# A change to a kernel

A Trainium2 kernel in raw Bass. Each change is traced through the code before it is run; then its result is given, and at the end why.

## The inputs

From the reference program:

~~~python
kernel_name = 'mk_adaln_ffn_d2_seqx_r4_a1afc7'
~~~

The reference program's inputs, by name, type and shape:

~~~text
x: float32 [32, 64, 1024]
cond_128: float32 [32, 128]
fside_S_0: float32 [64]
L0_cond_weight: float32 [64, 16, 9]
L0_cond_c_weight: float32 [64, 128]
L0_ffn_weight: float32 [1024, 1024]
L0_ffn_bias: float32 [1024]
L0_ffn_lora_A: float32 [3, 16, 1024]
L0_ffn_lora_B: float32 [3, 1024, 16]
L0_ffn_lora_start_indices: int32 [4]
L1_cond_W0: float32 [128, 128]
L1_cond_b0: float32 [128]
L1_cond_W1: float32 [128, 128]
L1_cond_b1: float32 [128]
L1_cond_W2: float32 [128, 8]
L1_cond_b2: float32 [8]
L1_cond_weight: float32 [8, 64, 64, 1]
L1_cond_bias_k: float32 [8, 64]
L1_ffn_A: float32 [64, 16, 1024]
L1_ffn_B: float32 [64, 1024, 16]
L1_ffn_Wr: float32 [64, 1024]
~~~

## The kernel

This version passes the check below. Parts that the changes do not touch are left out, as marked.

~~~python
from contextlib import ExitStack
import concourse.bass as bass
from concourse import mybir
# ... lines 4 to 9 stand in the diff
P = 128
NB, C, L = 32, 64, 1024
GROUPS = 4
GB = NB // GROUPS
NT = GB * C // P
TOK = NT * P
CG, CI, TAPS = 4, 16, 9
PH = 8
Q = L // PH
NCH = L // P
HALF = 512
KR_E, RANK, TOPK = 64, 16, 16
LORA = 3 * 16
FIRST = (("ident", 128), ("cond", 32), ("c_weight", 64), ("fside", 1), ("frow", 64), ("b0", 1), ("b1", 1), ("w2", 8), ("b2", 8))
LATER = (("mix_b", 64), ("batch_row", 32), ("adapter", 1), ("one", 1), ("mix_w", 512))
LORA_LO = 64
LORA_M = LORA_LO + LORA
# ... lines 27 to 45 left out
def adaln_ffn_kernel(nc, conv_x, x, taps, pieces, first_consts, hidden_w, later_consts, lora_a, lora_b,
                     starts, wr, expand, spread, out):
    with ExitStack() as ctx:
        def sb(name, shape, dt=F32):
            return ctx.enter_context(nc.sbuf_tensor(name, shape, dt))
        def sem(name):
            return ctx.enter_context(nc.semaphore(name))
# ... lines 53 to 55 left out
        x1 = sb("x1", [P, NT, L])
# ... lines 57 to 62 left out
        partial = sb("partial", [P, 2, HALF])
        toep = sb("toep", [P, CG, 2, P])
        ones = sb("ones", [P, P])
        cond_bc = sb("cond_bc", [P, GB, C])
        mixb_bc = sb("mixb_bc", [P, GB, C])
        agg = sb("agg", [P, NT, C])
# ... lines 69 to 76 stand in the diff
        lora_s2 = sb("lora_s2", [P, TOK], F32R)
        lora_mask = sb("lora_mask", [P, NB])
        top = sb("top", [P, NT, 16])
        left = sb("left", [P, 2, NT, KR_E])
        expd = sb("expd", [P, NT, KR_E])
        gate = sb("gate", [P, NT, KR_E])
        stat = sb("stat", [P, 3, NT])
# ... lines 84 to 88 left out
        hid = sb("hid", [P, 2, NB])
        ctx_t = sb("ctx_t", [P, GB])
        biases = sb("biases", [NB, 2, C])
        att = sb("att", [NB, 3, KC])
        attstat = sb("attstat", [NB, 3])
        att_t = sb("att_t", [P, NB])
        att_pair = sb("att_pair", [P, NB // 2, KC])
        def columns(tile, names, name):
            at = 0
            for n, w in names:
                if n == name:
                    return tile[:, at:at + w]
                at += w
        ident, cond_t, cw_t, fs, frow, b0s, b1s, w2s, b2s = (columns(consts1, FIRST, n) for n, _ in FIRST)
# ... lines 103 to 108 stand in the diff
        w1s = gate[:, 2:4, :].rearrange("p t e -> p (t e)")
        hidden_stage = gate[:, :, :].rearrange("p t e -> p (t e)")
        att_diag = expd[:, :, :].rearrange("p t e -> p (t e)").rearrange("p (b k) -> p b k", k=KC)
        reached = left[:, 0, 0:2, :].rearrange("p t e -> p (t e)").rearrange("p (n b) -> p n b", b=NB)
        count = left[:, 0, 2, :].rearrange("p (n b) -> p n b", b=NB)
        lora_b_stage = x1[:, 1, :]
        diag = x1[0:C, 2, 0:GB * C].rearrange("p (b c) -> p b c", b=GB)
        banks = [ctx.enter_context(nc.psum_tensor(f"bank{i}", [P, HALF], F32)) for i in range(8)]
# ... lines 117 to 119 left out
        s_later = sem("s_later")
        s_starts = sem("s_starts")
        s_lora_a = sem("s_lora_a")
        s_lora_b = sem("s_lora_b")
        s_wr = sem("s_wr")
        s_ones = sem("s_ones")
# ... lines 126 to 129 left out
        s_p_att = sem("s_p_att")
# ... lines 131 to 136 left out
        s_const_hi = sem("s_const_hi")
# ... lines 138 to 140 left out
        s_adapter = sem("s_adapter")
        s_const_lo = sem("s_const_lo")
# ... lines 143 to 165 left out
        s_conv = sem("s_conv")
        s_lora_h = sem("s_lora_h")
# ... lines 168 to 173 stand in the diff
        s_mix = sem("s_mix")
        s_item = sem("s_item")
# ... lines 176 to 186 left out
        s_gate_hi = sem("s_gate_hi")
        s_gates_out = sem("s_gates_out")
# ... lines 189 to 194 stand in the diff
        def step_used(eng, g, n):
            if n < 14:
# ... lines 197 to 240 left out
        def _(sp):
            def load_raw(r, piece):
                sp.dma_start(raw[:, r % RAWS, :], pieces[piece]).then_inc(s_raw[r % RAWS], 16)
# ... lines 244 to 246 left out
            def load_x(g, th, h):
                cols = slice(h * HALF, (h + 1) * HALF)
# ... lines 249 to 254 left out
            def store(g, t, h, read):
                sp.wait_ge(s_o, g * 22 + read)
                cols = slice(h * HALF, (h + 1) * HALF)
# ... lines 258 to 265 left out
            def cond_bias(g):
                sp.wait_ge(s_item, g * ITEMS + CONV0 + GB)
# ... lines 268 to 270 left out
            def mix_bias(g):
                sp.wait_ge(s_item, g * ITEMS + MIX0 + NCH)
# ... lines 273 to 275 left out
            def first_raw(n):
                sp.dma_start(raw_first(n), pieces[n]).then_inc(s_raw[n % 3], 16)
            def load_weights(unit, i):
                piece = (0, 0, 16, 16)[unit] + (0, 4, 2, 6)[i] + unit % 2
                sp.dma_start(raw_weights(unit, i), pieces[piece]).then_inc(s_comb_in[i], 16)
            def keep_weights(unit, step):
                i = (0, 1, 3, 2)[step]
                at = (0, 0, 8, 8)[unit] + 2 * step + unit % 2
                sp.wait_ge(s_comb_lo, 4 * unit + step + 1)
                sp.dma_start(kept[at, 0], kept_hi(unit, i).bitcast(F32)).then_inc(s_comb[i], 16)
                sp.dma_start(kept[at, 1], kept_lo(unit, i).bitcast(F32)).then_inc(s_comb[i], 16)
# ... lines 287 to 294 left out
            sp.dma_start(hidden_stage, hidden_w).then_inc(s_hidden_w, 16)
# ... lines 296 to 299 left out
            sp.dma_start(starts_i[:, :], starts.to_broadcast([P, 4])).then_inc(s_starts, 16)
            first_raw(1)
            sp.dma_start(consts2[:, :], later_consts).then_inc(s_later, 16)
            sp.dma_start(lora_a_raw, lora_a).then_inc(s_lora_a, 16)
            first_raw(2)
            sp.dma_start(lora_b_stage, lora_b).then_inc(s_lora_b, 16)
            sp.dma_start(wr_raw, wr).then_inc(s_wr, 16)
            def first_group():
# ... lines 308 to 314 left out
                next_raw(4)
                sp.wait_ge(s_lo, CONV0 + GB)
# ... lines 317 to 323 stand in the diff
                    for th in range(2):
                        load_x(0, th, h)
                next_raw(6)
                next_raw(7)
                sp.wait_ge(s_out_ctx, 16)
# ... lines 329 to 333 left out
                for i in range(4):
                    sp.wait_ge(s_comb_in[i], 16)
# ... lines 336 to 351 left out
                for i in range(4):
                    sp.wait_ge(s_comb_in[i], 32)
# ... lines 354 to 379 left out
            def group(g, last):
# ... lines 381 to 421 left out
                if g == 1:
                    for i in range(4):
                        sp.wait_ge(s_comb[i], 32 * 4)
# ... lines 425 to 458 left out
            for i in range(4):
                sp.wait_ge(s_stored[i], 32 * GROUPS)
        @block.gpsimd
# ... lines 462 to 471 stand in the diff
                    nonlocal step
                    ins.then_inc(s_adapter, 1)
                    step += 1
                    if wait:
                        pool.wait_ge(s_adapter, step)
                pool.wait_ge(s_later, 16)
                pool.wait_ge(s_starts, 16)
                then(pool.tensor_copy(starts_f[:, :], starts_i[:, :]))
                for n in range(4):
                    then(pool.tensor_scalar(reached[:, n, :], brow, starts_f[:, n:n + 1], None, ALU.is_ge), n == 3)
                low, high, least = count[:, 0, :], count[:, 1, :], lora_mask[:, :]
                then(pool.tensor_scalar(low, reached[:, 0, :], -1.0, 2.0, ALU.mult, ALU.add))
                then(pool.tensor_tensor(low, low, reached[:, 1, :], ALU.mult))
                then(pool.tensor_tensor(low, low, reached[:, 0, :], ALU.add))
                then(pool.tensor_tensor(high, reached[:, 3, :], low, ALU.subtract), False)
                then(pool.tensor_scalar(least, reached[:, 2, :], 3.0, None, ALU.mult))
# ... lines 488 to 494 stand in the diff
                for k in range(KC):
                    weight = att_pair[:, at, k:k + 1].to_broadcast([P, NT, C])
                    matrix = mixw[:, k:k + 1, :].to_broadcast([P, NT, C])
                    if k == 0:
                        pool.tensor_tensor(agg[:, :, :], weight, matrix, ALU.mult).then_inc(s_agg, 1)
                    else:
                        pool.tensor_tensor(agg_part[:, :, :], weight, matrix, ALU.mult).then_inc(s_agg, 1)
                        pool.wait_ge(s_agg, step + 2 * k)
                        pool.tensor_tensor(agg[:, :, :], agg[:, :, :], agg_part[:, :, :], ALU.add).then_inc(s_agg, 1)
                        pool.wait_ge(s_agg, step + 2 * k + 1)
            def onto_diagonal():
                for b in range(2):
# ... lines 507 to 522 stand in the diff
        def _(act):
            load_taps(act, 0)
            load_taps(act, 2)
            act.dma_start(consts1[:, :], first_consts).then_inc(s_first, 16)
            def split_raw(g, n):
                r = RAW_AT[n]
                raw_landed(act, g, r)
                act.activation(piece_hi[:, n % SLOTS, :], raw[:, r % RAWS, :], ACT.Copy).then_inc(s_piece_hi, 1)
            def split_hi(g, item, to, of):
                act.wait_ge(s_item, g * ITEMS + item + 1)
                act.activation(to, of, ACT.Copy).then_inc(s_hi, 1)
            def conv_hi(g, b):
                split_hi(g, CONV0 + b, u_conv(u_hi, b), u_conv(work, b))
            def sums_hi(g, at):
                for i, done in ((S1, 1), (S2, 3), (S4, 4), (S3, 4)):
                    act.wait_ge(s_sum, g * 8 - 8 + at + done)
                    of = (quarter(1, 1), quarter(0, 0), quarter(1, 0), quarter(0, 1))[i]
                    act.activation(sum_part(v_hi, i), of, ACT.Copy).then_inc(s_sum_hi, 1)
            def first_product(g, stage, to):
# ... lines 542 to 545 left out
                for s in range(2):
                    won(act, g, stage, 0, s)
# ... lines 548 to 556 stand in the diff
            def gates_exp(g):
                act.wait_ge(s_topk, 7 * g + 3)
                for t in range(NT):
                    act.activation(expd[:, t, :], left[:, 1, t, :], ACT.Exp,
                                   bias=stat[:, 0, t:t + 1]).then_inc(s_exp, 1)
            def gates_out(g, bank):
                act.wait_ge(s_gate_t, g + 1)
                act.activation(gate_t, banks[bank][0:KR_E, :], ACT.Copy).then_inc(s_gate_hi, 1)
                act.wait_ge(s_gate_hi, g + 1)
                act.dma_start(gates, gate_t).then_inc(s_gates_out, 16)
            def spread_gates(c):
                rows = gates[c * 8:(c + 1) * 8, None, :].to_broadcast([8, RANK, TOK])
                act.dma_start(gate_x[:, c % GATES, :], rows).then_inc(s_gate_x[c % GATES], 16)
# ... lines 570 to 573 left out
            def combined_hi(unit, step):
                i = (0, 1, 3, 2)[step]
                act.wait_ge(s_comb_sum, 4 * unit + step + 1)
                act.activation(kept_hi(unit, i), raw_weights(unit, i), ACT.Copy).then_inc(s_comb_hi, 1)
            def first_group():
                def hidden(n):
# ... lines 580 to 582 left out
                    act.activation(hid[:, n, :], banks[0][:, 0:NB], ACT.Gelu, bias=(b0s, b1s)[n]).then_inc(s_hid, 1)
                def spread_first():
                    act.wait_ge(s_p_ctx_bc, 1)
                    act.activation(cond_bc[:, :, :].rearrange("p b c -> p (b c)"), banks[1][:, :],
                                   ACT.Copy).then_inc(s_ctx_bc, 1)
                def biases_out(n, ready, step, done):
                    act.wait_ge(ready, step)
                    act.dma_start(spread[n:n + 1, :].rearrange("a (b c) -> (a b) c", c=C), biases[:, n, :]).then_inc(done, 16)
                def mix_bias():
                    act.wait_ge(s_out_mixb, 16)
                    act.dma_start(mixb_bc[:, :, :].rearrange("p b c -> p (b c)"),
                                  spread[1:2, 0:GB * C].to_broadcast([P, GB * C])).then_inc(s_mixb_bc, 16)
                def logits_exp():
                    act.wait_ge(s_att, 1)
# ... lines 597 to 608 stand in the diff
                    if n >= SLOTS:
                        piece_used(act, n - SLOTS)
                    act.activation(piece_hi[:, n % SLOTS, :], raw_first(n), ACT.Copy).then_inc(s_piece_hi, 1)
                hidden(0)
                spread_first()
                for b in range(GB):
# ... lines 615 to 621 left out
                    if b == 4:
                        split_first(1)
# ... lines 624 to 630 stand in the diff
                split_first(4)
# ... lines 632 to 637 stand in the diff
                    combined_hi(0, step)
                split_first(7)
# ... lines 640 to 681 left out
            def group(g, last):
# ... lines 683 to 688 left out
                        act.wait_ge(s_conv, g * GB + 1)
                        split_raw(g, 3)
# ... lines 691 to 696 stand in the diff
                next_split(15)
                for i, c in enumerate(CHUNKS):
# ... lines 699 to 731 left out
            first_group()
            for g in range(1, GROUPS):
# ... lines 734 to 740 stand in the diff
                dve.tensor_tensor(piece_lo[:, n % SLOTS, :], raw[:, r % RAWS, :],
                                  piece_hi[:, n % SLOTS, :].bitcast(F32), ALU.subtract).then_inc(s_piece_lo, 1)
            def split_lo(g, item, to, of, hi):
                dve.wait_ge(s_hi, g * ITEMS + item + 1)
                dve.tensor_tensor(to, of, hi, ALU.subtract).then_inc(s_lo, 1)
            def conv_item(b, bank):
                bias = cond_bc[:, b:b + 1, :].rearrange("p a (g o) -> p (a g) o", g=CG)
                dve.tensor_tensor(u_conv(work, b),
                                  banks[bank][:, :].rearrange("p (g j o) -> p g j o", g=CG, j=PH),
                                  bias[:, :, None, :].to_broadcast([P, CG, PH, CI]), ALU.add).then_inc(s_item, 1)
            def conv_lo(g, b):
                split_lo(g, CONV0 + b, u_conv(u_lo, b), u_conv(work, b), u_conv(u_hi, b).bitcast(F32))
            def masked(g, bank):
                dve.wait_ge(s_lora_h, g + 1)
                mask = lora_mask[0:LORA_M, bass.ds(g * GB, GB)]
                dve.tensor_tensor(lora_h[0:LORA_M, :].rearrange("p (b c) -> p b c", b=GB),
# ... lines 757 to 766 stand in the diff
            def add_partial(bank, s, done):
                dve.tensor_tensor(partial[:, s, :], partial[:, s, :], banks[bank][:, :], ALU.add).then_inc(done, 1)
            def mix_item(g, i, c, bank):
                dve.wait_ge(s_mix, g * NCH + i + 1)
                dve.tensor_tensor(work[:, c, :], banks[bank][:, :], mixb_bc[:, :, :].rearrange("p b c -> p (b c)"),
                                  ALU.add).then_inc(s_item, 1)
            def mix_lo(g, i, c):
                split_lo(g, MIX0 + i, v_lo[:, c, :], work[:, c, :], v_hi[:, c, :].bitcast(F32))
            def choose(g, bank):
                dve.wait_ge(s_score_n, g + 1)
                scores = left[:, 1, :, :]
                dve.tensor_reduce(scores.rearrange("p t e -> p (t e)"),
                                  banks[bank][:, :].rearrange("p (t a e) -> p t e a", t=NT, a=2), AX_X,
                                  ALU.add).then_inc(s_topk, 1)
# ... lines 781 to 786 left out
                dve.tensor_scalar(stat[:, 0, :], top[:, :, 0:1].rearrange("p t a -> p (t a)"), -1.0, None,
                                  ALU.mult).then_inc(s_topk, 1)
# ... lines 789 to 805 left out
                for t in range(NT):
                    last = dve.scalar_tensor_tensor(out=expd[:, t, :], in0=left[:, 1, t, :], scalar=NEG,
                                                    in1=expd[:, t, :], op0=ALU.is_equal, op1=ALU.mult,
                                                    accum_out=stat[:, 1, t:t + 1])
                last.then_inc(s_topk, 1)
                dve.wait_ge(s_topk, 7 * g + 7)
                dve.reciprocal(stat[:, 2, :], stat[:, 1, :]).then_inc(s_recip, 1)
                dve.wait_ge(s_recip, g + 1)
                for t in range(NT):
                    dve.tensor_scalar(gate[:, t, :], expd[:, t, :], stat[:, 2, t:t + 1], 2.0, ALU.mult,
                                      ALU.mult).then_inc(s_gate, 1)
            def gated(g, c, bank):
                dve.wait_ge(s_h, g * NCH + c + 1)
                dve.wait_ge(s_gate_x[c % GATES], g * (16 * NCH // GATES) + 16 * (c // GATES + 1))
                dve.tensor_tensor(work[:, c, :], banks[bank][:, :], gate_x[:, c % GATES, :], ALU.mult).then_inc(s_item, 1)
            def gated_lo(g, c):
                split_lo(g, H0 + c, u_lo[:, c, :], work[:, c, :], u_hi[:, c, :].bitcast(F32))
            def combine(unit, part=None):
                b11, b12, b21, b22 = (raw_weights(unit, i) for i in range(4))
                if part != 1:
                    for i in range(4):
                        dve.wait_ge(s_comb_in[i], 16 * (unit + 1))
                    dve.tensor_tensor(b11, b12, b11, ALU.subtract).then_inc(s_comb_sum, 1)
                    dve.tensor_tensor(b12, b22, b12, ALU.subtract).then_inc(s_comb_sum, 1)
# ... lines 830 to 832 left out
                dve.tensor_tensor(b22, b22, b11, ALU.subtract).then_inc(s_comb_sum, 1)
                dve.wait_ge(s_comb_sum, 4 * unit + 3)
                dve.tensor_tensor(b21, b21, b22, ALU.subtract).then_inc(s_comb_sum, 1)
            def combined_lo(unit, step):
                i = (0, 1, 3, 2)[step]
                dve.wait_ge(s_comb_hi, 4 * unit + step + 1)
                dve.tensor_tensor(kept_lo(unit, i), raw_weights(unit, i), kept_hi(unit, i).bitcast(F32),
                                  ALU.subtract).then_inc(s_comb_lo, 1)
            def first_group():
                def context():
                    dve.wait_ge(s_first, 16)
                    dve.wait_ge(s_p_ctx, 1)
                    dve.tensor_scalar(ctx_t[0:C, :], banks[3][0:C, 0:GB], fs[0:C], None, ALU.add).then_inc(s_ctx, 1)
                    dve.wait_ge(s_ctx, 1)
                    dve.tensor_tensor(diag, ident[0:C, None, 0:C].to_broadcast([C, GB, C]),
                                      ctx_t[0:C, :, None].to_broadcast([C, GB, C]), ALU.mult).then_inc(s_ctx, 1)
# ... lines 849 to 854 stand in the diff
                def softmax():
                    dve.wait_ge(s_att_exp, 1)
                    dve.reciprocal(attstat[:, 2:3], attstat[:, 1:2]).then_inc(s_att, 1)
                    dve.wait_ge(s_att, 2)
                    dve.tensor_scalar(att[:, 1, :], att[:, 0, :], attstat[:, 2:3], None, ALU.mult).then_inc(s_att, 1)
                    dve.wait_ge(s_att, 3)
                    dve.tensor_tensor(att_diag[0:NB], ident[0:NB, 0:NB, None].to_broadcast([NB, NB, KC]),
                                      att[:, 1, None, :].to_broadcast([NB, NB, KC]), ALU.mult).then_inc(s_mixb, 1)
                def mix_weights():
                    dve.wait_ge(s_p_att, 1)
                    dve.tensor_copy(att_t[0:KC, :], banks[6][0:KC, 0:NB]).then_inc(s_mixb, 1)
                    dve.wait_ge(s_p_att, 2)
                    both = banks[5][:, 0:NB * KC].rearrange("p (t b k) -> p t b k", b=2, k=KC)
                    dve.tensor_copy(att_pair[0:C], both[0:C, :, 0, :])
                    dve.tensor_copy(att_pair[C:P], both[C:P, :, 1, :]).then_inc(s_att, 1)
                def mix_bias():
# ... lines 871 to 877 stand in the diff
                    dve.tensor_tensor(to, of, hi.bitcast(F32), ALU.subtract).then_inc(s_const_lo, 1)
                def split_first(n):
                    dve.wait_ge(s_piece_hi, n + 1)
                    dve.tensor_tensor(piece_lo[:, n % SLOTS, :], raw_first(n),
                                      piece_hi[:, n % SLOTS, :].bitcast(F32), ALU.subtract).then_inc(s_piece_lo, 1)
                for b in range(GB):
# ... lines 884 to 888 left out
                    conv_item(b, 4 + b % 4)
                    if b:
# ... lines 891 to 896 stand in the diff
                        softmax_max()
                    if b == 6:
# ... lines 899 to 904 left out
                mix_weights()
                const_lo(1)
# ... lines 907 to 913 stand in the diff
                lora_rest(0)
                combine(0, 1)
# ... lines 916 to 920 left out
                for h in range(2):
                    for t in range(NT):
                        dve.wait_ge(s_x[2 * (t // 2) + h], 16)
                        dve.wait_ge(s_ffn, h * NT + t + 1)
                        add(banks[4 * h + t][:, :], t, h, s_f)
# ... lines 926 to 984 left out
            def group(g, last):
# ... lines 986 to 993 left out
                def sum_lo(at, i):
                    done = (1, 2, 4, 3)[i]
                    dve.wait_ge(s_sum_hi, g * 8 - 8 + at + done)
                    of = (quarter(1, 1), quarter(0, 0), quarter(1, 0), quarter(0, 1))[i]
# ... lines 998 to 1160 left out
        def _(pe):
            pe.wait_ge(s_ones, 1)
            for _ in range(WARM_UP):
                pe.matmul(banks[7][:, 0:P], ones[:, :], ones[:, :], start=True, stop=True)
            def product(to, left_hi, left_lo, right_hi, right_lo, first, last):
                pe.matmul(to, left_hi, right_hi, start=first, stop=False)
                pe.matmul(to, left_hi, right_lo, start=False, stop=False)
                return pe.matmul(to, left_lo, right_hi, start=False, stop=last)
            def split_done(g, item):
                pe.wait_ge(s_lo, g * ITEMS + item + 1)
            def columns_piece(n, c):
                return (piece_hi[:, n % SLOTS, c * HALF:(c + 1) * HALF], piece_lo[:, n % SLOTS, c * HALF:(c + 1) * HALF])
            def conv(b, bank, cg):
                for h in range(2):
                    mm = pe.matmul(banks[bank][:, cg * P:(cg + 1) * P], conv_in[:, b, cg, h:h + Q],
                                   toep[:, cg, 1 - h, :], start=(h == 0), stop=(h == 1))
                return mm
            def lora_first(g, bank):
                for k in range(NCH):
                    for part in (u_hi, u_lo):
# ... lines 1181 to 1191 stand in the diff
                    mm = pe.matmul(banks[bank][:, t * P:(t + 1) * P], x1[:, t, c * P:(c + 1) * P],
                                   blockdiag[:, t, :], start=True, stop=True)
                mm.then_inc(s_mix, 1)
            def score(g, i, c, bank):
                split_done(g, MIX0 + i)
                pe.matmul(banks[bank][:, :], wr_r[:, c, :], v_hi[:, c, :], start=(i == 0), stop=False)
                mm = pe.matmul(banks[bank][:, :], wr_r[:, c, :], v_lo[:, c, :], start=False, stop=(i == NCH - 1))
                if i == NCH - 1:
                    mm.then_inc(s_score, 1)
            def h_part(c, n, bank, ks, order):
                for k in ks:
                    cols = slice(k * P, (k + 1) * P)
                    mm = product(banks[bank][:, :], piece_hi[:, n % SLOTS, cols], piece_lo[:, n % SLOTS, cols],
# ... lines 1205 to 1218 left out
            def first_group():
                def context():
                    pe.wait_ge(s_first, 16)
                    pe.matmul(banks[3][0:C, 0:GB], cw_t, cond_t[:, 0:GB], start=True, stop=True).then_inc(s_p_ctx, 1)
# ... lines 1223 to 1239 left out
                def mix_weights():
                    pe.wait_ge(s_mixb, 1)
                    pe.wait_ge(s_item, CONV0 + 7)
                    pe.transpose(banks[6][0:KC, 0:NB], att[:, 1, :], ident[0:NB, 0:NB]).then_inc(s_p_att, 1)
                    pe.matmul(banks[5][:, 0:NB * KC], ones[0:NB, :], att_diag[0:NB].rearrange("p b k -> p (b k)"),
                              start=True, stop=True).then_inc(s_p_att, 1)
                def mix_bias():
                    pe.wait_ge(s_mixb, 2)
                    pe.wait_ge(s_later, 16)
                    pe.wait_ge(s_item, CONV0 + 5)
                    pe.matmul(banks[4][0:NB, 0:C], att_t[0:KC, :], mixb[0:KC, :], start=True, stop=True).then_inc(s_p_att, 1)
                def piece_ready(n):
                    pe.wait_ge(s_piece_lo, n + 1)
                def ffn_piece(n):
                    h, j = n // 4, n % 4
                    piece_ready(n)
# ... lines 1256 to 1261 stand in the diff
                                         u_lo[:, k, t * P:(t + 1) * P], *columns_piece(n, c), k == 0, False)
# ... lines 1263 to 1276 stand in the diff
                        piece_ready(8 + c)
                        if c == 7:
# ... lines 1279 to 1312 left out
                pe.wait_ge(s_const_lo, 1)
                lora_first(0, 4)
                ffn_piece(3)
                pe.wait_ge(s_lora_masked, 1)
                for n in range(4, 8):
                    ffn_piece(n)
                for i in range(NCH + LAG):
                    if i < NCH:
                        if i == 0:
                            pe.wait_ge(s_bd, 2)
# ... lines 1323 to 1357 left out
            def group(g):
# ... lines 1359 to 1399 left out
                split_done(g, CONV0 + 7)
                pe.wait_ge(s_o, g * 22)
# ... lines 1402 to 1429 stand in the diff
                    if c >= 6 and ks[0] == 0:
                        pe.wait_ge(s_item, g * ITEMS + H0 + c - 5)
                    h_part(c, 14 + c, H_BANKS[c], ks, CHUNKS if c == 0 else range(NCH))
                for i in range(NCH + LAG):
                    if i < NCH:
                        if i == 0:
                            pe.wait_ge(s_bd, 2 * g + 2)
# ... lines 1437 to 1476 left out
def kernel(x, cond_128, fside_S_0, L0_cond_weight, L0_cond_c_weight, L0_ffn_weight, L0_ffn_bias,
# ... lines 1478 to 1492 left out
    rows = np.arange(P)
    adapter = (rows % LORA_LO) // RANK
    def side_by_side(names, parts):
        for (name, width), part in zip(names, parts, strict=True):
# ... lines 1497 to 1533 left out
~~~

## The check

Each version is built for the chip and then run in the instruction-level simulator with its race detector on. The run must end, and the outputs must be finite and agree with the reference within bounds. A version can fail by a data race, a semaphore race, a deadlock, NaN or inf, wrong values, a read of memory that it has not written, or a refusal by the build. The simulator fills memory that was never written with NaN and refuses most reads of bytes that still belong to an earlier tile.

## Change 1, to the kernel above

~~~diff
--- before.py
+++ after.py
@@ -4,6 +4,7 @@
 F32 = mybir.dt.float32
 F32R = mybir.dt.float32r
 I32 = mybir.dt.int32
+U32 = mybir.dt.uint32
 ALU = mybir.AluOpType
 ACT = mybir.ActivationFunctionType
 AX_X = mybir.AxisListType.X
@@ -69,8 +70,8 @@
         agg_part = sb("agg_part", [P, NT, C])
         blockdiag = sb("blockdiag", [P, NT, P])
         lora_a_r = sb("lora_a_r", [P, PH, LORA_M], F32R)
-        lora_m1 = sb("lora_m1", [P, L], F32R)
-        lora_m2 = sb("lora_m2", [P, L], F32R)
+        lora_m = sb("lora_m", [P, 4, HALF], F32R)
+        lora_row = sb("lora_row", [P, NB // 2], U32)
         wr_r = sb("wr_r", [P, NCH, P], F32R)
         small = sb("small", [P, TOK])
         lora_s1 = sb("lora_s1", [P, TOK], F32R)
@@ -103,6 +104,9 @@
         mixb, brow, acol, ecol, mixw = (columns(consts2, LATER, n) for n, _ in LATER)
         mixw = mixw.rearrange("p (k c) -> p k c", c=C)
         lora_h, score_t, gate_t = small, small, small[0:KR_E, :]
+        place = ones[:, :]
+        place_r = place.bitcast(F32R)
+        lora_m1, lora_m2 = (lora_m[:, 2 * n:2 * n + 2, :].rearrange("p s n -> p (s n)") for n in range(2))
         lora_a_raw = small[:, 0:PH * LORA].rearrange("p (k m) -> p k m", m=LORA)
         wr_raw = blockdiag[:, :, :].rearrange("p t n -> p (t n)").rearrange("p (k m) -> p k m", m=KR_E)
         w0s = gate[:, 0:2, :].rearrange("p t e -> p (t e)")
@@ -168,6 +172,13 @@
         s_lora_masked = sem("s_lora_masked")
         s_lora_s = sem("s_lora_s")
         s_lora_lo = sem("s_lora_lo")
+        s_lora_rest = sem("s_lora_rest")
+        s_lora_placed = sem("s_lora_placed")
+        s_lora_rows = sem("s_lora_rows")
+        s_gather = [sem(f"s_gather{slot}") for slot in range(4)]
+        s_row = sem("s_row")
+        s_rows = sem("s_rows")
+        s_place = sem("s_place")
         s_ffn = sem("s_ffn")
         s_fin = sem("s_fin")
         s_bd = sem("s_bd")
@@ -189,6 +200,7 @@
         s_gate_x = [sem(f"s_gate_x{n}") for n in range(GATES)]
         s_h = sem("s_h")
         gates = nc.dram_tensor("gates", (KR_E, TOK), F32, kind="Internal").ap()
+        lora_rows = nc.dram_tensor("lora_rows", (2, 160, HALF), F32, kind="Internal").ap()
         kept = nc.dram_tensor("kept", (16, 2, P, L), F32, kind="Internal").ap()
         def raw_landed(eng, g, r):
             eng.wait_ge(s_raw[r % RAWS], g * (16 * 10) + 16 * (r // RAWS - 1))
@@ -317,7 +329,7 @@
                 for i in range(4):
                     load_weights(0, i)
                 next_raw(5)
-                sp.wait_ge(s_const_hi, 4)
+                sp.wait_ge(s_const_hi, 3)
                 sp.wait_ge(s_const_lo, 3)
                 sp.wait_ge(s_p_ctx_bc, 1)
                 for h in range(2):
@@ -462,10 +474,7 @@
         def _(pool):
             pool.memset(ones[:, :], 1.0).then_inc(s_ones, 1)
             pool.memset(lora_a_r[:, :, :].bitcast(F32), 0.0).then_inc(s_ones, 1)
-            pool.memset(lora_s2[:, :].bitcast(F32), 0.0).then_inc(s_ones, 1)
-            pool.wait_ge(s_ones, 3)
-            pool.memset(lora_s2[96:P, :].bitcast(F32), 1.0).then_inc(s_ones, 1)
-            pool.wait_ge(s_ones, 4)
+            pool.memset(lora_s1[:, :].bitcast(F32), 0.0).then_inc(s_ones, 1)
             def adapters():
                 step = 0
                 def then(ins, wait=True):
@@ -488,7 +497,64 @@
                 then(pool.tensor_tensor(high, high, reached[:, 2, :], ALU.mult))
                 then(pool.tensor_tensor(high, high, least, ALU.add))
                 then(pool.tensor_tensor(high, high, low, ALU.add))
-                then(pool.tensor_scalar(lora_mask[:, :], high, 2.0, acol, ALU.subtract, ALU.is_equal))
+                then(pool.tensor_scalar(lora_mask[:, :], high, 2.0, acol, ALU.subtract, ALU.is_equal), False)
+                least_row, quarter_row, row = (stat[:, 1, n:n + 1] for n in range(3))
+                then(pool.tensor_scalar(low, high, 2.0, 0.0, ALU.subtract, ALU.max), False)
+                then(pool.tensor_scalar(least_row, acol, 3.0, 2.0, ALU.is_ge, ALU.mult), False)
+                then(pool.tensor_scalar(quarter_row, acol, 2.0, 32.0, ALU.is_ge, ALU.mult))
+                pool.wait_ge(s_row, 1)
+                then(pool.tensor_tensor(row, quarter_row, stat[:, 0, 0:1], ALU.add), False)
+                then(pool.tensor_scalar(low, low, least_row, 48.0, ALU.max, ALU.mult))
+                then(pool.tensor_scalar(low, low, row, None, ALU.add))
+                for b in range(2):
+                    rows = slice(b * C, (b + 1) * C)
+                    then(pool.tensor_copy(lora_row[rows, :], low[rows, :].rearrange("p (t b) -> p t b", b=2)[:, :, b]))
+            def placement():
+                first, second = agg_part[:, 0, 0:RANK], agg_part[:, 0, RANK:2 * RANK]
+                halves = place_r[:, :].rearrange("p (b j) -> p b j", b=2)
+                pool.wait_ge(s_p_att, 2)
+                pool.memset(place[:, :], 0.0).then_inc(s_place, 1)
+                pool.tensor_tensor(first, ident[:, 0:RANK], ident[:, RANK:2 * RANK], ALU.add).then_inc(s_place, 1)
+                pool.tensor_tensor(second, ident[:, LORA_LO:LORA_LO + RANK],
+                                   ident[:, LORA_LO + RANK:LORA_LO + 2 * RANK], ALU.add).then_inc(s_place, 1)
+                pool.wait_ge(s_place, 3)
+                for n in range(2):
+                    pool.tensor_tensor(halves[:, :, n * RANK:(n + 1) * RANK],
+                                       first[:, None, :].to_broadcast([P, 2, RANK]),
+                                       ident[:, None, 2 * RANK:3 * RANK].to_broadcast([P, 2, RANK]),
+                                       ALU.add).then_inc(s_place, 1)
+                pool.tensor_tensor(halves[:, :, 2 * RANK:3 * RANK], second[:, None, :].to_broadcast([P, 2, RANK]),
+                                   ident[:, None, LORA_LO + 2 * RANK:LORA_M].to_broadcast([P, 2, RANK]),
+                                   ALU.add).then_inc(s_place, 1)
+                pool.tensor_copy(halves[:, :, LORA:LORA + 2],
+                                 ident[:, None, LORA:LORA + 1].to_broadcast([P, 2, 2])).then_inc(s_place, 1)
+                pool.wait_ge(s_place, 7)
+            def store_rows():
+                pool.wait_ge(s_const_hi, 2)
+                pool.wait_ge(s_const_lo, 2)
+                for h in range(2):
+                    cols = slice(h * HALF, (h + 1) * HALF)
+                    by_adapter = lora_rows[h, 0:3 * LORA, :].rearrange("(a j) n -> a j n", a=3)
+                    for part, rows in ((0, lora_m1[0:LORA, cols]), (1, lora_m2[LORA_LO:LORA_M, cols]),
+                                       (2, lora_m1[0:LORA, cols])):
+                        pool.dma_start(by_adapter[:, part * RANK:(part + 1) * RANK, :],
+                                       rows.bitcast(F32)).then_inc(s_rows, 16)
+                    pool.dma_start(lora_rows[h, 3 * LORA:3 * LORA + 1, :],
+                                   lora_m1[LORA:LORA + 1, cols].bitcast(F32)).then_inc(s_rows, 16)
+                    pool.dma_start(lora_rows[h, 3 * LORA + 1:3 * LORA + 2, :],
+                                   lora_m2[LORA_M:LORA_M + 1, cols].bitcast(F32)).then_inc(s_rows, 16)
+                    pool.dma_start(lora_rows[h, 3 * LORA + 2:3 * LORA + RANK, :],
+                                   lora_m1[LORA + 1:LORA + RANK - 1, cols].bitcast(F32)).then_inc(s_rows, 16)
+                pool.wait_ge(s_rows, 16 * 12)
+            def gather(g, h, t, slot):
+                at = g * NT + t
+                pool.indirect_dma_start(lora_m[:, slot, :].bitcast(F32), None,
+                                        lora_rows.rearrange("h r n -> (h r) n"),
+                                        bass.IndirectOffsetOnAxis(ap=lora_row[:, at:at + 1], axis=0),
+                                        element_offset=h * 160 * HALF).then_inc(s_gather[slot], 16)
+            def gathered(count):
+                for slot in range(4):
+                    pool.wait_ge(s_gather[slot], 16 * count)
             def mix_weights(g):
                 at = slice(g * NT, (g + 1) * NT)
                 step = g * (2 * KC - 1)
@@ -507,16 +573,35 @@
                     rows = slice(b * C, (b + 1) * C)
                     pool.tensor_copy(blockdiag[rows, :, rows], agg[rows, :, :]).then_inc(s_bd, 1)
             adapters()
+            store_rows()
+            for t in range(NT):
+                gather(0, 0, t, (t + 2) % 4)
+            gathered(1)
+            placement()
             pool.wait_ge(s_att, 4)
             mix_weights(0)
             pool.wait_ge(s_const_lo, 3)
             pool.memset(blockdiag[:, :, :], 0.0).then_inc(s_ones, 1)
-            pool.wait_ge(s_ones, 5)
+            pool.wait_ge(s_ones, 4)
             for g in range(GROUPS):
                 pool.wait_ge(s_conv, g * GB + 1)
                 onto_diagonal()
+                if g == 0:
+                    pool.wait_ge(s_ffn, 4)
+                    for t in range(NT):
+                        gather(0, 1, t, t)
+                    pool.wait_ge(s_ffn, 8)
+                else:
+                    for pair in range(2):
+                        pool.wait_ge(s_ffn, g * 8 + 2 * pair + 2)
+                        for s in range(2):
+                            gather(g, 1 - pair, 2 + s, 2 * pair + s)
                 if g < GROUPS - 1:
-                    pool.wait_ge(s_ffn, g * 8 + 1)
+                    for pair in range(2):
+                        pool.wait_ge(s_ffn, g * 8 + 2 * pair + 6)
+                        for s in range(2):
+                            gather(g + 1, 1 - pair, s, 2 * pair + s)
+                    gathered(2 * g + 3)
                     pool.wait_ge(s_bd, 2 * g + 2)
                     mix_weights(g + 1)
         @block.scalar
@@ -548,9 +633,15 @@
                     act.activation(partial[:, s, :], banks[to[s]][:, :], ACT.Copy).then_inc(s_partial, 1)
             def lora_parts(g):
                 act.wait_ge(s_lora_masked, g + 1)
-                act.activation(lora_s1[0:LORA_M, :], lora_h[0:LORA_M, :], ACT.Identity,
-                               bias=ecol[0:LORA_M, 0:1]).then_inc(s_lora_s, 1)
-                act.activation(lora_s2[LORA_LO:LORA_M, :], lora_h[0:LORA, :], ACT.Copy).then_inc(s_lora_s, 1)
+                act.activation(lora_s2[0:LORA_LO, :], lora_h[0:LORA_LO, :], ACT.Identity,
+                               bias=ecol[0:LORA_LO, 0:1]).then_inc(s_lora_s, 1)
+            def lora_placed(g, bank):
+                act.wait_ge(s_lora_placed, g + 1)
+                for b in range(2):
+                    rows = slice(b * C, (b + 1) * C)
+                    of = banks[bank][rows, :].rearrange("p (t b c) -> p t b c", b=2, c=C)[:, :, b, :]
+                    act.activation(lora_s1[rows, :].rearrange("p (t b c) -> p t b c", b=2, c=C)[:, :, b, :], of,
+                                   ACT.Copy).then_inc(s_lora_rows, 1)
             def score_out(g, bank):
                 act.wait_ge(s_score, g + 1)
                 act.activation(score_t[:, :], banks[bank][:, :], ACT.Copy).then_inc(s_score_t, 1)
@@ -597,12 +688,11 @@
                     act.activation(att[:, 0, :], banks[2][0:NB, 0:KC], ACT.Exp, bias=attstat[:, 0:1],
                                    accum_out=attstat[:, 1:2]).then_inc(s_att_exp, 1)
                 def const_hi(n):
-                    if n != 2:
-                        act.wait_ge((s_lora_a, s_lora_b, None, s_wr)[n], 16)
+                    act.wait_ge((s_lora_a, s_lora_b, s_wr)[n], 16)
                     if n == 0:
-                        act.wait_ge(s_ones, 4)
-                    to, of = ((lora_a_r[:, :, 0:LORA], lora_a_raw), (lora_m1[:, :], lora_b_stage),
-                              (lora_m2[0:LORA_LO, :], x1[0:LORA_LO, 1, :]), (wr_r[:, :, 0:KR_E], wr_raw))[n]
+                        act.wait_ge(s_ones, 3)
+                    to, of = ((lora_a_r[:, :, 0:LORA], lora_a_raw), (lora_m1, lora_b_stage),
+                              (wr_r[:, :, 0:KR_E], wr_raw))[n]
                     act.activation(to, of, ACT.Copy).then_inc(s_const_hi, 1)
                 def split_first(n):
                     act.wait_ge(s_raw[n % 3], 16 * (n // 3 + 1))
@@ -624,7 +714,7 @@
                     if b == 5:
                         const_hi(0)
                         logits_exp()
-                for n in range(1, 4):
+                for n in range(1, 3):
                     const_hi(n)
                 split_first(2)
                 split_first(3)
@@ -632,6 +722,7 @@
                 biases_out(1, s_mixb, 3, s_out_mixb)
                 mix_bias()
                 lora_parts(0)
+                lora_placed(0, 5)
                 split_first(5)
                 split_first(6)
                 for step in range(4):
@@ -691,6 +782,7 @@
                 first_product(g, 0, (4, 5))
                 sums_hi(g, 0)
                 lora_parts(g)
+                lora_placed(g, 0)
                 next_split(8)
                 next_split(9)
                 next_split(14)
@@ -734,7 +826,7 @@
                 group(g, g == GROUPS - 1)
         @block.vector
         def _(dve):
-            dve.wait_ge(s_ones, 4)
+            dve.wait_ge(s_ones, 3)
             def split_raw(g, n):
                 r = RAW_AT[n]
                 dve.wait_ge(s_piece_hi, g * RAWS_G + (5 + r))
@@ -757,10 +849,14 @@
                                   banks[bank][0:LORA_M, :].rearrange("p (b c) -> p b c", b=GB),
                                   mask[:, :, None].to_broadcast([LORA_M, GB, C]), ALU.mult).then_inc(s_lora_masked, 1)
             def lora_rest(g):
-                dve.wait_ge(s_lora_s, 2 * g + 1)
+                dve.wait_ge(s_lora_s, g + 1)
                 dve.wait_ge(s_lora_masked, g + 1)
-                dve.tensor_tensor(lora_s2[0:LORA, :], lora_h[0:LORA, :], lora_s1[0:LORA, :].bitcast(F32),
-                                  ALU.subtract).then_inc(s_lora_lo, 1)
+                rest = left[LORA_LO:LORA_M].rearrange("p a t e -> p (a t e)")
+                dve.tensor_tensor(rest, lora_h[0:LORA, :], lora_s2[0:LORA, :].bitcast(F32),
+                                  ALU.subtract).then_inc(s_lora_rest, 1)
+                dve.wait_ge(s_lora_rest, g + 1)
+                dve.tensor_tensor(lora_s2[LORA_LO:LORA_M, :], lora_h[LORA_LO:LORA_M, :], rest,
+                                  ALU.add).then_inc(s_lora_lo, 1)
             def add(of, t, h, done):
                 half = x1[:, t, h * HALF:(h + 1) * HALF]
                 dve.tensor_tensor(half, half, of, ALU.add).then_inc(done, 1)
@@ -849,6 +945,12 @@
                 def rest_of_context():
                     dve.wait_ge(s_p_ctx, 2)
                     dve.tensor_copy(biases[:, 0, :], banks[2][0:NB, 0:C]).then_inc(s_ctx, 1)
+                def row_numbers():
+                    dve.wait_ge(s_later, 16)
+                    dve.scalar_tensor_tensor(out=left[:, 1, 0:2, :].rearrange("p t e -> p (t e)").rearrange(
+                        "p (n b) -> p n b", b=NB), in0=ident.rearrange("p (n b) -> p n b", b=NB), scalar=1.0,
+                        in1=brow[:, None, :].to_broadcast([P, P // NB, NB]), op0=ALU.mult, op1=ALU.mult,
+                        accum_out=stat[:, 0, 0:1]).then_inc(s_row, 1)
                 def softmax_max():
                     dve.wait_ge(s_p_logit, 1)
                     dve.tensor_reduce(attstat[:, 0:1], banks[2][0:NB, 0:KC], AX_X, ALU.max, negate=True).then_inc(s_att, 1)
@@ -871,7 +973,7 @@
                     dve.wait_ge(s_p_att, 3)
                     dve.tensor_copy(biases[:, 1, :], banks[4][0:NB, 0:C]).then_inc(s_mixb, 1)
                 def const_lo(n):
-                    dve.wait_ge(s_const_hi, (1, 2, 4)[n])
+                    dve.wait_ge(s_const_hi, n + 1)
                     to, of, hi = ((lora_a_r[:, :, LORA_LO:LORA_M], lora_a_raw, lora_a_r[:, :, 0:LORA]),
                                   (lora_m2[LORA_LO:P, :], x1[LORA_LO:P, 1, :], lora_m1[LORA_LO:P, :]),
                                   (wr_r[:, :, KR_E:P], wr_raw, wr_r[:, :, 0:KR_E]))[n]
@@ -891,6 +993,7 @@
                         conv_lo(0, b - 1)
                     if b == 1:
                         rest_of_context()
+                        row_numbers()
                     if b == 4:
                         split_first(0)
                     if b == 5:
@@ -907,7 +1010,7 @@
                 const_lo(2)
                 split_first(3)
                 mix_bias()
-                dve.wait_ge(s_adapter, 14)
+                dve.wait_ge(s_adapter, 22)
                 split_first(4)
                 combine(0, 0)
                 masked(0, 4)
@@ -1181,11 +1284,13 @@
                         mm = pe.matmul(banks[bank][0:LORA_M, :], lora_a_r[:, k, :], part[:, k, :],
                                        start=(k == 0 and part is u_hi), stop=(k == NCH - 1 and part is u_lo))
                 mm.then_inc(s_lora_h, 1)
-            def lora_second(h, t, bank, start):
-                pe.matmul(banks[bank][:, :], lora_s1[0:LORA_M, t * P:(t + 1) * P],
-                          lora_m1[0:LORA_M, h * HALF:(h + 1) * HALF], start=start, stop=False)
-                pe.matmul(banks[bank][:, :], lora_s2[0:LORA_M + 1, t * P:(t + 1) * P],
-                          lora_m2[0:LORA_M + 1, h * HALF:(h + 1) * HALF], start=False,
+            def lora_place(g, bank):
+                pe.wait_ge(s_lora_lo, g + 1)
+                pe.matmul(banks[bank][:, :], place_r[0:LORA_M, :], lora_s2[0:LORA_M, :], start=True,
+                          stop=True).then_inc(s_lora_placed, 1)
+            def lora_second(gathered, t, slot, bank, start):
+                pe.wait_ge(s_gather[slot], gathered)
+                pe.matmul(banks[bank][:, :], lora_s1[:, t * P:(t + 1) * P], lora_m[:, slot, :], start=start,
                           stop=True).then_inc(s_ffn, 1)
             def mix(c, bank):
                 for t in range(NT):
@@ -1256,6 +1361,9 @@
                     for t in range(NT):
                         if n == 0:
                             split_done(0, CONV0 + 2 * t + 1)
+                        if n == 3 and t == NT - 1:
+                            pe.wait_ge(s_place, 7)
+                            lora_place(0, 5)
                         for c in range(2):
                             k = 2 * j + c
                             mm = product(banks[4 * h + t][:, :], u_hi[:, k, t * P:(t + 1) * P],
@@ -1263,14 +1371,11 @@
                         if t == NT - 1:
                             mm.then_inc(s_piece_used, 1)
                         if n == 7:
-                            lora_second(1, t, 4 + t, False)
+                            lora_second(32, t, t, 4 + t, False)
                     if n == 3:
-                        pe.wait_ge(s_lora_s, 2)
-                        pe.wait_ge(s_lora_lo, 1)
-                        pe.wait_ge(s_const_hi, 3)
-                        pe.wait_ge(s_const_lo, 2)
+                        pe.wait_ge(s_lora_rows, 2)
                         for t in range(NT):
-                            lora_second(0, t, t, False)
+                            lora_second(16, t, (t + 2) % 4, t, False)
                 order = tuple(range(NCH))
                 def h_of(c, ks):
                     if ks[0] == 0:
@@ -1402,28 +1507,27 @@
                 lora_first(g, 0)
                 sum_ready(1)
                 winograd(4, (2, 3), v_hi, v_lo, sum_of(S1), True)
+                lora_place(g, 0)
                 sum_ready(2)
                 pe.wait_ge(s_partial, g * 4 - 2)
                 winograd(6, (4, 5), v_hi, v_lo, sum_of(S2), True)
                 sum_ready(3)
-                pe.wait_ge(s_lora_masked, g + 1)
+                pe.wait_ge(s_lora_rows, 2 * g + 2)
                 winograd(8, (1, 0), v_hi, v_lo, sum_of(S4), False)
-                pe.wait_ge(s_lora_s, 2 * g + 2)
-                pe.wait_ge(s_lora_lo, g + 1)
-                for s in range(2):
-                    lora_second(1, s, 1 - s, False)
+                for s in range(2):
+                    lora_second(g * 32 + 16, s, s, 1 - s, False)
                 sum_ready(4)
                 pe.wait_ge(s_f, g * 24 + 6)
                 winograd(10, (2, 3), v_hi, v_lo, sum_of(S3), True)
                 for s in range(2):
-                    lora_second(0, s, 6 + s, False)
+                    lora_second(g * 32 + 16, s, 2 + s, 6 + s, False)
                 pe.wait_ge(s_f, g * 24 + 8)
                 for s in range(2):
-                    lora_second(1, 2 + s, 4 + s, True)
+                    lora_second(g * 32 + 32, 2 + s, s, 4 + s, True)
                 pe.wait_ge(s_f, g * 24 + 12)
                 winograd(12, (1, 0), u_hi, u_lo, block_of(1, 1), False)
                 for s in range(2):
-                    lora_second(0, 2 + s, 1 - s, False)
+                    lora_second(g * 32 + 32, 2 + s, 2 + s, 1 - s, False)
                 def h_of(c, ks):
                     if ks[0] == 0 and c:
                         raw_ready(14 + c)
~~~

### Trace

1. The hunks, in order.
- `U32` is added. `lora_m1`/`lora_m2` give way to `lora_m` [P, 4, HALF] and `lora_row` [P, 16] U32.
- `place`/`place_r` alias `ones`. `lora_m1` is slots 0-1 of `lora_m` and `lora_m2` is slots 2-3.
- New semaphores: `s_lora_rest`, `s_lora_placed`, `s_lora_rows`, `s_gather[4]`, `s_row`, `s_rows`, `s_place`. New DRAM tensor `lora_rows` (2, 160, 512).
- SP: the `s_const_hi` wait goes from 4 to 3.
- Pool: the memsets change, `adapters` gains index arithmetic, and `placement`, `store_rows`, `gather`, `gathered` and new `s_ffn` waits are added.
- ACT: `lora_parts` is one op, `lora_placed` is new, `const_hi` has three items.
- DVE: `s_ones` 3, `lora_rest` in two ops through `left`, `row_numbers`, `const_lo` wait n+1, `s_adapter` 22.
- PE: `lora_place` into bank 5 (g=0) or bank 0, and `lora_second` becomes one matmul on a gathered slot.

2. Counts.
- `s_ones`: three memsets give 3, and `blockdiag` gives 4. ACT and DVE wait for 3, Pool for 4.
- `s_const_hi`: items 0, 1, 2 give 3. `const_lo(n)` waits n+1, and `store_rows` waits 2, which is `lora_m1`.
- `s_adapter`: 1+4+3+2+3+1 = 14, the old constant. Added 3+1+2+2 = 8, total 22.
- `s_rows`: 6 DMAs × 2 halves = 12, waited as `16 * 12`.
- `s_place`: 1+2+2+1+1 = 7.
All five agree.

3. Do the unwaited `then(..., False)` ops leave a gap? The mask op, the `low` op and `least_row` read `high` or `acol` and write different places. The waited `quarter_row` step (value 18) requires all 18 increments. `row` is unwaited, and the next op reads only `low` and `least_row`, then waits for 20, which covers `row` before `tensor_scalar(low, low, row, ...)`. `stat[:, 0, 0:1]` is behind `s_row`. `row_numbers` dumps into `left[:, 1, 0:2]`, while Pool uses `left[:, 0, ...]`, so the bytes are disjoint.

4. Are the gathered rows written? `by_adapter` fills rows 0..143, then 144, 145, and 146..159. The index is 48·max(adapter, least_row) + quarter_row + Σ ident·brow. If `brow` holds 0..31 per column, the sum is p mod 32. With `acol = (p % 64) // 16`: q = 0..31 gives 48a + q, q = 32..47 gives 48a + 32 + (q − 32), and q = 48..63 gives 96 + 32 + 16..31 = 144..159 when a ≤ 2. An adapter above 2 would leave the range; the contents of `batch_row` and `starts` are left out. The sources `lora_m1[0:63]` come from `const_hi(1)` on all partitions, and `lora_m2[64:113]` from `const_lo(1)` on 64..127.

5. Do the first gathers clash with `store_rows`? They overwrite all four slots, and `pool.wait_ge(s_rows, 16 * 12)` precedes them. `const_lo(1)`'s read of `lora_m1` is covered by `s_const_lo` ≥ 2.

6. Slot reuse and `s_gather` values.
- g=0, h=0: each slot reaches 16, and PE waits 16 on slot (t+2)%4.
- After `s_ffn` ≥ 4, h=1 takes each slot to 32, and PE waits 32.
- After `s_ffn` ≥ 8, the waits for 6 and 8 are already met and the g=1 gathers give 48. `gathered(3)` waits 48, and PE waits 1·32+16 = 48.
- g=1: `s_ffn` 10 frees slots 0, 1, and 12 frees slots 2, 3, giving 64 = 32+32. Then 14 and 16 free them again, giving 80 = `gathered(5)` = 2·32+16.
- g=3: 112, then 128 after `s_ffn` 26 and 28.
Each regather waits on an `s_ffn` value raised by a matmul that itself waited for the slot's previous value, so one DMA is in flight per semaphore. The halves match the old calls: (1,s), (0,s), (1,2+s), (0,2+s).

7. The removed `pool.wait_ge(s_ffn, g * 8 + 1)` guarded `mix_weights(g + 1)`. The wait for g·8+8 now precedes it and is stronger.

8. `placement` overwrites `ones`. The printed readers are the warm-up and the `mix_weights` matmul that raises `s_p_att` to 2, which Pool awaits. `agg_part` reads finish at `wait_ge(s_place, 7)` before `mix_weights(0)`. Other PE readers of `ones` stand in lines left out. A memset covers all columns, so `place_r[0:112]` is fully written. The F32 memset under an F32R view has the same form as the `lora_a_r` memset.

9. Bank 5 at g=0. `lora_place(0, 5)` follows `s_lora_lo` ≥ 1. DVE raises that after `mix_weights()`, which reads bank 5, and after the conv items, with later DVE waits between them. The next PE write is `ffn_piece(4)`, t=1, behind `pe.wait_ge(s_lora_rows, 2)`. The removed `s_lora_s` and `s_const` waits are carried through `s_lora_lo` and `s_gather`. The retained `s_lora_masked` wait guards bank 4.

10. Can g=0 deadlock? PE at n=3, t=3 needs `s_place` 7 and `s_lora_lo` 1. Pool needs `s_const_lo` 2 and `s_p_att` 2, both earlier. DVE runs `split_first(4)`, `combine(0, 0)`, `masked`, `lora_rest`. ACT runs `split_first(4)`, `mix_bias`, `lora_parts`, `lora_placed`, then `split_first(5)`. `split_first(4)` may need `piece_used(4 - SLOTS)`, a piece below 3 for SLOTS ≥ 2; SLOTS is left out. `split_first(5)` now sits behind `lora_placed`, and PE needs it only at n=5. The printed lines form no cycle.

11. Bank 0 for g ≥ 1. `lora_place(g, 0)` waits for `s_lora_lo` g+1, which is after `masked` read bank 0. ACT's `lora_placed` comes after `sums_hi(g, 0)`, whose inputs are DVE sums. The DVE order of `lora_rest` against `sum_lo` is left out. `winograd(8, (1, 0), ..., False)` follows `s_lora_rows` 2g+2, which replaces the `s_lora_masked` wait. If that flag meant accumulation onto bank 0, the old `lora_first(g, 0)` would already have destroyed the sum, so bank 0 holds no open group there.

12. `lora_s1` rewrite. `lora_placed(g)` follows `lora_place(g)`, and the Trainium skill (TensorE page) states that matmuls complete in program order, so the `lora_second` reads of g−1 are done. The off-diagonal blocks stay zero from the memset. `lora_s2` readers are ordered the same way through `s_lora_h` and `s_lora_masked`. Rows 0..63 come from ACT and 64..111 from DVE, which is exactly `[0:LORA_M]`. `lora_h[0:64]` is written by `masked`.

13. Operand legality in `lora_rest`. The first op reads `lora_h[0:48]` and `lora_s2[0:48]`, both starting at partition 0, and writes partition 64, a shift the removed ACT copy also made. The second has both inputs at partition 64, which meets the equal-start rule of the Trainium skill (VectorE page). `left` holds 2·4·64 = 512 columns. Its other users are Pool, closed by `s_adapter` 22, and `choose`, on DVE; the ACT read in `gates_exp` finishes before DVE's gate step through waits that are left out.

14. Values. Place row j<16 sums rows j, 16+j, 32+j (hi parts, only one adapter unmasked), repeated for j 16..31. Rows 32..47 take the lo rows 64.., and rows 48, 49 take the `ecol` row. The gathered rows pair as B-hi, B-lo, B-hi, bias-hi, bias-lo, and zeros meet finite rows 146..159. This keeps the hi/lo product. Space grows by 64 bytes.

15. Weighing. No printed line yields a certain fault. The remaining risks are the index range in step 4, the indirect DMA into an F32R tensor through a bitcast, and the DVE order in left-out lines. The riskiest new access is the regather into `lora_m` slots, closed by `pool.wait_ge(s_ffn, g * 8 + 2 * pair + 2)` and `pe.wait_ge(s_gather[slot], gathered)`. The forecast is a pass.

Verdict before the run: it passes the check (chance of passing: 62 in 100).

### Result

The version failed with a data race.

~~~text
RaceCondition: Serialization hazard (Pool instruction with Q7 core 0 reading SBUF partitions 64-79 then Pool instruction with Q7 core 4 reading SBUF partitions 64-79): the earlier instruction is Pool instruction #71 and engine Pool is only synchronized with Pool instructions through #69 when the current instruction issues; two Q7 cores both reading, or both writing, the same 16 SBUF partitions at the same time can corrupt data and hang the Pool engine (seen on trn2 hardware). Make the Pool engine wait for the earlier instruction's completion before it issues the current one.
Earlier instruction:
I-703 :  PL TensorCopy out=[dt.float32@blockdiag_set+32832:[[512, 64], [128, 4], [1, 64]]] in=[dt.float32@agg_set+16384:[[256, 64], [1, 256]]]  update:S[s_bd]++1
Current instruction:
I-707 :  PL DMACopy out=[dt.float32@lora_m_set:[[2048, 128], [1, 512]]] in=[dt.float32@lora_rows_set:[[512, 320], [1, 512]], dt.uint32@lora_row_set:[[16, 128], [1, 1]], R[Pool_last_index_705]] queue=qPoolDynamic mode=Copy oob_is_err=True cce_op=AluOpType.bypass single_packet=False ant_dge_precooked=False  update:S[s_gather0]+=16
~~~

## Trying a fix

The message sets two Pool instructions against each other. The earlier, #71, is the `b == 1` copy of `onto_diagonal()`: it starts at partition 64, so Q7 core 0 serves partitions 64-79. The current one is `gather(0, 1, 0, 0)`, the first with `s_gather[0]` after that copy; core 4 reads `lora_row` on the same partitions. Between them Pool waits only for `s_ffn`, and Pool is known complete only through #69. The change set this off by putting gathers behind `onto_diagonal()`; `s_bd` was waited only before `mix_weights(g + 1)`. A repair must make Pool wait for both copies, which is `s_bd` at `2 * g + 2`, before either gather branch. Directly after `onto_diagonal()` one line serves every group, the last included. The two `lora_row` copies are already waited through `s_adapter`, and `gathered(...)` closes the gathers before the next copies.

~~~diff
--- before.py
+++ after.py
@@ -587,4 +587,5 @@
                 pool.wait_ge(s_conv, g * GB + 1)
                 onto_diagonal()
+                pool.wait_ge(s_bd, 2 * g + 2)
                 if g == 0:
                     pool.wait_ge(s_ffn, 4)
~~~

Each `onto_diagonal()` adds 2 to `s_bd`, so `2 * g + 2` counts both copies of group g, and every following gather is ordered after them. The wait depends only on Pool's own issued copies, so it adds no cycle; no count or space changes. The later equal wait becomes redundant. The risk is a fault that the stopped run never reached: the later slot reuse, the DVE order around `left`, or the values. That keeps the chance well below certain. Chance of passing: 76 in 100.

The patched version passed the check.

The run confirms that the wait after `onto_diagonal()` removes the race, and the check found no other fault behind it. It is a cure: both copies complete before a gather issues. The try says that a repair must wait for both copies, but only the `b == 1` copy is in the reported pair. The `b == 0` copy starts at partition 0, as the gather's `lora_row` operand does, so its cores serve the same partitions in both; the count `2 * g + 2` takes in both copies. It gives up the possible overlap of those copies with the gathers and keeps the change whole. The `else` branch had the same gap, but no run tested it alone.

## Why change 1 failed

The rule comes from the message: two Q7 cores must not both read, or both write, the same 16 SBUF partitions at the same time. Here the two reads are of different tensors. The cores are counted from the start partition of the operand, so core 0 serves partitions 64-79 in the copy and core 4 serves them in the gather. Waiting for `s_ffn` at 4 implies nothing about the copies, since PE raises that count before its `pe.wait_ge(s_bd, 2)`. Before the change, `pool.wait_ge(s_bd, 2 * g + 2)` preceded the next Pool instruction. The Trainium skill (GPSIMD Engine Reference) states that consecutive Pool instructions are no barrier between cores.

The trace in hindsight. No step visited the Pool neighbour of the second batch of gathers. Step 6 wrote "After `s_ffn` ≥ 4, h=1 takes each slot to 32" and checked only slot reuse against PE, as if a gather needed ordering only on the bytes it shares. Step 7 examined the removed `s_ffn` wait and missed that the copies were now unwaited when the gathers issue. Step 15's "No printed line yields a certain fault" is false: the printed Pool lines issue the gathers after `onto_diagonal()` with no wait on `s_bd` between them.

Step 3 miscounts: the mask op is 14, so the `quarter_row` step waits for 17, not 18, and the wait covering `row` is 19, not 20; its conclusion holds. Step 8's "same form as the `lora_a_r` memset" is inexact: `place` is an F32 tensor viewed as F32R, the reverse case. Step 13's list of the other users of `left` omits `row_numbers`, which step 3 had described; the Pool wait on `s_row` and the DVE wait for `s_adapter` 22 order it, so the conclusion holds. The trace named no second fault, and the run of the patched version showed none.

To carry over. When a change puts a Pool instruction or an indirect DMA on the Pool queue, list the earlier Pool instructions that Pool has not yet waited for, and compare which Q7 core serves each group of 16 partitions in each. Where two different cores would both read, or both write, the same group, Pool must wait for the earlier instruction's completion, even where the tensors differ. A wait on another engine's semaphore covers it only if that increment depends on the completion of the earlier Pool instruction.
